# A change to a kernel

A Trainium2 kernel in raw Bass. Each change is traced through the code before it is run; then its result is given, and at the end why.

## The inputs

From the reference program:

~~~python
kernel_name = 'mk_sandwich_d1_jaxref_r8_6d38cf'
~~~

The reference program's inputs, by name, type and shape:

~~~text
L0_attn_x: float32 [4, 1024, 256]
L0_attn_wq: float32 [256, 2048]
L0_attn_wk: float32 [256, 512]
L0_attn_wv: float32 [256, 64]
L0_attn_wo: float32 [256, 256]
L0_ffn_w_up_q: int32 [1024, 256]
L0_ffn_w_up_scale: float32 [1024, 4]
L0_ffn_b_up: float32 [1024]
L0_ffn_w_up_lora_a: float32 [256, 16]
L0_ffn_w_up_lora_b: float32 [16, 1024]
L0_ffn_w_down_q: int32 [256, 1024]
L0_ffn_w_down_scale: float32 [256, 16]
L0_ffn_b_down: float32 [256]
L0_ffn_w_down_lora_a: float32 [1024, 16]
L0_ffn_w_down_lora_b: float32 [16, 256]
~~~

## The kernel

This version passes the check below. Parts that the changes do not touch are left out, as marked.

~~~python
from contextlib import ExitStack
import numpy as np
import concourse.bass as bass
from concourse import mybir
F32 = mybir.dt.float32
F32R = mybir.dt.float32r
F16 = mybir.dt.float16
BF16 = mybir.dt.bfloat16
I32 = mybir.dt.int32
ALU = mybir.AluOpType
ACT = mybir.ActivationFunctionType
AX_X = mybir.AxisListType.X
P = 128
B, S, D = 4, 1024, 256
NH, NG, DQK, DV = 16, 4, 128, 16
REP = NH // NG
WIN, FRONT = 64, 32
HID, RANK = 1024, 16
QBLK = 64
THETA = 10000.0
EPS = 1e-5
CH = 512
NC = B * S // CH
HALVES = S // CH
KC = D // P
HC = HID // P
BLK = CH // WIN
KEYS = 2 * WIN + FRONT
SLOTS = NG * BLK // 2
VP = 3 * (DV + 1)
PSCALE = 2.0 ** 14
MASKED = -1e30
ROPES = NG * (REP + 1)
ROPE_ORDER = ([("k", 0)] + [("q", 0, h) for h in range(REP)] + [("k", 1), ("k", 2)]
              + [("q", g, h) for g in (1, 2) for h in range(REP)] + [("k", 3)]
              + [("q", 3, h) for h in range(REP)])
ROPE_AT = {tile: n for n, tile in enumerate(ROPE_ORDER)}
PER_CHUNK = {"rope": ROPES, "vt": 1, "vw": 1, "vf": 1, "ot": 2, "wo": 2, "xa": 2, "up": 8,
             "down": 2, "xn": 2, "wt": 3, "wu": 4, "wd": 4}
def rope(*tile):
    return ("rope", ROPE_AT[tile])
NOW, NEXT, LAST, SETUP = 0, 1, -1, "setup"
JOBS = {
    0: [(NOW, rope("q", 1, 0)), (NOW, rope("q", 1, 1))],
    1: [(NOW, ("vw", 0)), (NOW, ("vf", 0)), (NOW, rope("q", 1, 2))],
    2: [(NOW, rope("q", 1, 3))],
    3: [(LAST, ("ot", 0)), (LAST, ("ot", 1))],
    4: [(LAST, ("wo", 0)), (LAST, ("wo", 1)), (NOW, rope("q", 2, 0))],
    5: [(NOW, rope("q", 2, 1)), (NOW, rope("q", 2, 2))],
    6: [(NOW, rope("q", 2, 3)), (NOW, rope("k", 3))],
    7: [(LAST, ("xa", 0)), (LAST, ("xa", 1))],
    8: [(LAST, ("up", 0)), (NOW, rope("q", 3, 0)), (LAST, ("up", 1)), (NOW, rope("q", 3, 1))],
    9: [(LAST, ("up", 2)), (NOW, rope("q", 3, 2)), (LAST, ("up", 3)), (NOW, rope("q", 3, 3))],
    10: [(NEXT, ("xn", 0)), (NEXT, ("xn", 1)), (LAST, ("down", 0))],
    11: [(LAST, ("up", 4)), (LAST, ("up", 5)), (NEXT, rope("k", 0))],
    12: [(LAST, ("up", 6)), (LAST, ("up", 7)), (NEXT, rope("q", 0, 0))],
    13: [(NEXT, rope("q", 0, 1)), (NEXT, rope("q", 0, 2))],
    14: [(NEXT, rope("q", 0, 3)), (LAST, ("down", 1))],
    15: [(NEXT, ("vt", 0)), (NEXT, rope("k", 1)), (NEXT, rope("k", 2))],
}
SETUP_JOBS = {3: [("wt", 0), ("wt", 1), ("wt", 2)], 5: [("wu", 0)], 6: [("wu", 1)], 7: [("wu", 2)],
              8: [("wu", 3)], 10: [("wd", 0)], 11: [("wd", 1)], 12: [("wd", 2)], 13: [("wd", 3)]}
PROLOGUE = [(NEXT, ("xn", 0)), (NEXT, ("xn", 1)), (NEXT, rope("k", 0))] + [
    (NEXT, rope("q", 0, h)) for h in range(REP)] + [
    (NEXT, ("vt", 0)), (NEXT, rope("k", 1)), (NEXT, rope("k", 2))]
EPILOGUE = [(LAST, ("ot", 0)), (LAST, ("ot", 1)), (LAST, ("wo", 0)), (LAST, ("wo", 1)),
            (LAST, ("xa", 0)), (LAST, ("xa", 1))] + [(LAST, ("up", n)) for n in range(4)] + [
            (LAST, ("down", 0))] + [(LAST, ("up", n)) for n in range(4, 8)] + [(LAST, ("down", 1))]
FLUSH = (3, 7, 10, 15)
BANKS = 3
LN = 5
FIRST, MIDDLE, FINAL = "first", "middle", "final"
def jobs_of(body, slot):
    found = [j for j in JOBS[slot] if not (body == FIRST and j[0] == LAST)
             and not (body == FINAL and j[0] == NEXT)]
    if body == FIRST:
        found = [(SETUP, j) for j in SETUP_JOBS.get(slot, [])] + found
    return found
def plan_banks(jobs, before):
    n, plan = len(jobs), []
    held = dict(enumerate(before))
    for i, job in enumerate(jobs):
        bank = (i - n) % BANKS
        plan.append((job, bank, held.get(bank)))
        held[bank] = job
    return plan, [held[b] for b in range(BANKS)]
def older(jobs):
    return [(label if label == SETUP else label - 1, job) for label, job in jobs]
def build(nc, x, wq, wk, wv, wo, up_q, up_scale, b_up, up_a, up_b, down_q, down_scale, b_down,
          down_a, down_b, tables, mask01, mask2, ident32, ident16, out):
    ctx = ExitStack()
    with ctx:
        def sb(name, shape, dt=F32):
            return ctx.enter_context(nc.sbuf_tensor(name, shape, dt))
        def sem(name):
            return ctx.enter_context(nc.semaphore(name))
# ... lines 97 to 101 left out
        wdn_hl = [sb(f"wdn_{p}", [P, HC, D], F32R) for p in "hl"]
# ... lines 103 to 105 left out
        bdn = sb("bdn", [P, D])
# ... lines 107 to 111 left out
        xa = sb("xa", [P, 4, D])
# ... lines 113 to 118 left out
        vt = sb("vt", [4 * DV, WIN + CH])
# ... lines 120 to 132 left out
        x2_hl = [sb(f"x2_{p}", [P, HC, CH // 2], F32R) for p in "hl"]
# ... lines 134 to 136 left out
        yo = scratch[:, 2048:3072].rearrange("p (t d) -> p t d", t=4)
# ... lines 138 to 156 left out
        ring = [ctx.enter_context(nc.psum_tensor(f"ring{b}", [P, CH], F32)) for b in range(BANKS)]
        ps_s = ctx.enter_context(nc.psum_tensor("ps_s", [P, 2, 512], F32))
        ps_t = ctx.enter_context(nc.psum_tensor("ps_t", [P, 1024], F32))
        ps_v = ctx.enter_context(nc.psum_tensor("ps_v", [P, 512], F32))
        done = {k: sem(f"{k}_done") for k in PER_CHUNK}
        high = {k: sem(f"{k}_high") for k in ("xn", "ot", "xa", "wu", "wd", "vw", "vf")}
        taken = {k: sem(f"{k}_taken") for k in PER_CHUNK}
# ... lines 164 to 180 left out
        ln_step = [sem(f"ln{i}_steps") for i in range(4)]
# ... lines 182 to 186 left out
        x2l_done = sem("hidden_low_done")
        y_norm = sem("network_normalised")
        x1_free = sem("x1_free")
        stored = [sem(f"stored{i}") for i in range(2)]
# ... lines 191 to 203 left out
        WSEQ = ["wk", "wq0", "wv", "wq1", "wq2", "wq3", "wo"]
        x_v = x.rearrange("b (c t p) d -> (b c) p t d", p=P, t=4)
        out_v = out.rearrange("b (c f t p) d -> (b c) f p t d", p=P, f=2, t=2)
        def count(c, label, kind, n):
            if label == SETUP:
                return n + 1
            per = PER_CHUNK[kind]
            return c * per + (label * per + n + 1)
        def half_of(c, label):
            return (c + label) % HALVES
        def sets(c, n):
            return c * SLOTS + (n + 1)
        def over_chunks(e, body_of):
            body_of(0, FIRST)
            with e.Fori(1, NC - 1) as c:
                body_of(c, MIDDLE)
            body_of(NC - 1, FINAL)
        def planned(body):
            jobs = [j for n in range(SLOTS) for j in jobs_of(body, n)]
            plan, tail = plan_banks(jobs, older(PROLOGUE[-BANKS:]))
            by_slot, at = [], 0
            for n in range(SLOTS):
                k = len(jobs_of(body, n))
                by_slot.append(plan[at:at + k])
                at += k
            return by_slot, tail
# ... lines 230 to 232 left out
        def held(e, q, value):
            e.wait_ge(q, value)
            e.sem_inc(gates[e.engine], 1)
# ... lines 236 to 238 left out
            def load_x(c, waited):
                if waited:
                    sp.wait_ge(done["xn"], count(c, NOW, "xn", 1))
                    sp.dma_start(xa[:, :, :], x_v[bass.ds(c + 1, 1)].rearrange("a p t d -> p (a t) d")).then_inc(ld_x, 16)
                else:
                    sp.dma_start(xa[:, :, :], x_v[0]).then_inc(ld_x, 16)
            def load_tables(c, label):
                src = tables[bass.ds(half_of(c, label), 1)] if not isinstance(c, int) else \
                    tables[half_of(c, label):half_of(c, label) + 1]
                sp.dma_start(cs[:, :, :], src.rearrange("a p t n -> p (a t) n")).then_inc(ld_cs, 16)
            def load_masks(c, label):
                src = mask01[bass.ds(half_of(c, label), 1)] if not isinstance(c, int) else \
                    mask01[half_of(c, label):half_of(c, label) + 1]
                sp.dma_start(m01[:, :, :], src.rearrange("a p t n -> p (a t) n")).then_inc(ld_m, 16)
            def load_wq(g):
                if g >= 2:
                    sp.wait_ge(w_lo, WSEQ.index(f"wq{g - 2}") + 1)
                sp.dma_start(wq_st[:, g % 2, :, :],
                             wq.rearrange("(k p) n -> p k n", p=P)[:, :, g * 512:(g + 1) * 512]
                             ).then_inc(ld_w[f"wq{g}"], 16)
            def store(c, f):
                sp.wait_ge(x1_free, c * 2 + (f - 2 + 2))
                at = out_v[bass.ds(c - 1, 1), f].rearrange("a p t d -> p (a t) d")
                sp.dma_start(at, yo[:, 2 * f:2 * f + 2, :]).then_inc(stored[f], 16)
# ... lines 263 to 287 left out
            def setup_loads_late():
                sp.wait_ge(w_lo, len(WSEQ))
                sp.dma_start(deq.bitcast(I32).rearrange("p (k n) -> p k n", k=HC),
                             up_q.rearrange("(k p) n -> p k n", p=P)).then_inc(ld_w["upq"], 16)
                sp.wait_ge(padded, 1)
                sp.dma_start(upb_st[0:RANK, :], up_b).then_inc(ld_w["rank"], 16)
                sp.dma_start(dnb_st[0:RANK, :], down_b).then_inc(ld_w["rank"], 16)
            def setup_loads_last():
                sp.wait_ge(done["wu"], 4)
                sp.dma_start(deq.bitcast(I32).rearrange("p (k n) -> p k n", k=KC),
                             down_q.rearrange("(k p) n -> p k n", p=P)).then_inc(ld_w["downq"], 16)
            def body_of(c, body):
                if body != FINAL:
                    load_x(c, True)
                if body == FIRST:
                    setup_loads_late()
                    setup_loads_last()
                else:
                    sp.wait_ge(x1_free, c * 2 - 1)
                    sp.dma_start(x1, x_v[bass.ds(c - 1, 1)].rearrange("a p t d -> p (a t) d")
                                 ).then_inc(ld_x1, 16)
                if body != FINAL:
                    sp.wait_ge(taken["rope"], count(c, NOW, "rope", ROPES - 1))
                    sp.wait_ge(sin_done, count(c, NOW, "rope", ROPES - 1))
                    load_tables(c, NEXT)
                if body != FIRST:
                    store(c, 0)
                if body != FINAL:
                    sp.wait_ge(s_done, sets(c, SLOTS - 4))
                    load_masks(c, NEXT)
                if body != FIRST:
                    store(c, 1)
# ... lines 320 to 328 left out
        def _(pe):
            PASSES = ((0, 0), (0, 1), (1, 0))
            def claim(c, before):
                if before is not None:
                    label, (kind, n) = before
                    held(pe, taken[kind], count(c, label, kind, n))
# ... lines 335 to 354 left out
            def transposes(c, m, body):
                pe.wait_ge(exp_done, sets(c, m))
                if body != FIRST or m:
                    pe.wait_ge(pl_done, sets(c, m - 1))
                for k in range(4):
                    pe.transpose(ps_t[:, k * P:(k + 1) * P], prob[:, k, 0:P], id32[:, :])
                pe.wait_ge(pf_done, sets(c, m))
                pe.transpose(ps_t[:, 4 * P:5 * P], pfront[:, :], id32[:, :]).then_inc(t_done, 1)
# ... lines 363 to 384 left out
            def three_passes(to, terms, start=True):
                for i, (a, b) in enumerate(terms):
                    for j, (pa, pb) in enumerate(PASSES):
                        mm = pe.matmul(to, a[pa], b[pb], start=start and i == 0 and j == 0,
                                       stop=i == len(terms) - 1 and j == len(PASSES) - 1)
                return mm
            def job(c, plan):
# ... lines 392 to 429 left out
                elif kind == "wo":
                    if n == 0:
                        pe.wait_ge(taken["ot"], count(c, label, "ot", 1))
                    for i in range(2):
                        t = 2 * n + i
# ... lines 435 to 441 left out
                elif kind == "up":
                    if n == 0:
                        pe.wait_ge(taken["xa"], count(c, label, "xa", 1))
                    f, h0 = n // 4, 2 * (n % 4)
                    for i in range(2):
                        at = (h0 + i) * P
                        mm = three_passes(to[:, i * 256:(i + 1) * 256],
                                          [([w[:, k, at:at + P] for w in wup_hl],
                                            [o[:, k, f * 256:(f + 1) * 256] for o in ot_hl]) for k in range(KC)])
                elif kind == "down":
                    pe.wait_ge(x2l_done, count(c, label, "up", 4 * n + 3))
                    for i in range(2):
                        mm = three_passes(to[:, i * D:(i + 1) * D],
                                          [([o[:, k, i * P:(i + 1) * P] for o in x2_hl], [w[:, k, :] for w in wdn_hl])
                                           for k in range(HC)])
                elif kind == "wt":
                    pe.wait_ge(ld_w["small"], 96)
                    blocks = [upa_st[:, k, :] for k in range(KC)] if n == 0 else \
                        [dna_st[:, 4 * (n - 1) + k, :] for k in range(4)]
                    for i, a in enumerate(blocks):
                        mm = pe.transpose(to[0:RANK, i * P:(i + 1) * P], a, id32[:, :])
                elif kind == "wu":
                    if n == 0:
                        pe.wait_ge(taken["wt"], 3)
                        pe.wait_ge(ld_w["rank"], 32)
                        pe.wait_ge(deq_done, 1)
# ... lines 468 to 474 left out
                elif kind == "wd":
                    if n == 0:
                        pe.wait_ge(deq_done, 2)
                    for i in range(2):
# ... lines 479 to 481 left out
                        for o in range(KC):
                            t = deq.rearrange("p (k n) -> p k n", k=KC)[:, o, h * P:(h + 1) * P]
                            mm = pe.matmul(to[:, i * D + o * P:i * D + (o + 1) * P], t, id32[:, :],
                                           start=False, stop=True, skip_group_check=True)
                mm.then_inc(done[kind], 1)
            def body_of(c, body):
                slots, _ = planned(body)
                for n in range(SLOTS):
                    scores(c, n, body)
                    if body != FIRST or n >= 1:
                        transposes(c, n - 1, body)
                    if n == 1 and body != FIRST:
                        values(c, n - 2, body)
                    for plan in slots[n]:
                        job(c, plan)
                    if n >= 2 or (n == 0 and body != FIRST):
                        values(c, n - 2, body)
# ... lines 499 to 506 left out
        def hi_lo(kind, n, bank):
            to = ring[bank][:, :]
            if kind == "xn":
                return [t[:, n, :] for t in xt_hl], to
            if kind == "xa":
                return [t[:, n, :] for t in ot_hl], to
            if kind == "ot":
                return [t[:, :, n * 256:(n + 1) * 256].rearrange("p h (b q) -> p b h q", q=WIN) for t in ot_hl], \
                    to.rearrange("p (b h q) -> p b h q", b=4, h=2)
            if kind == "wu":
                return [t[:, n // 2, (n % 2) * 512:(n % 2 + 1) * 512] for t in wup_hl], to
            return [t[:, 2 * n:2 * n + 2, :] for t in wdn_hl], to.rearrange("p (k n) -> p k n", k=2)
# ... lines 519 to 532 left out
        def _(act):
            def exp(c, n):
                act.wait_ge(max_done, sets(c, n))
                if not (isinstance(c, int) and c == 0 and n == 0):
                    act.wait_ge(t_done, sets(c, n - 1))
                for k in range(4):
                    e = nc.scalar.activation(prob[:, k, :],
                                             ps_s[:, k // 2, (k % 2) * KEYS:(k % 2 + 1) * KEYS],
                                             ACT.Exp, bias=nmax[:, n % 2, k:k + 1])
                e.then_inc(exp_done, 1)
            def prob_high(c, m):
                act.wait_ge(t_done, sets(c, m))
                nc.scalar.activation(p_hl[0][:, m % 2, :], ps_t[:, 0:5 * P], ACT.Copy, scale=PSCALE
                                     ).then_inc(ph_done, 1)
            def split_weight(name):
                i = WSEQ.index(name)
                act.wait_ge(ld_w[name], 32 if name == "wo" else 16)
                for src, parts in weight(name):
                    e = nc.scalar.activation(parts[0], src, ACT.Copy)
                e.then_inc(w_hi, 1)
            def item(c, plan):
                (label, (kind, n)), bank, _ = plan
                ps = ring[bank]
                act.wait_ge(done[kind], count(c, label, kind, n))
                if kind == "rope":
                    if not (isinstance(c, int) and c + label == 0 and n < 2):
                        act.wait_ge(rot_done, count(c, label, kind, n - 2))
                    nc.scalar.activation(turned[0:64, n % 2, :], ps[64:128, :], ACT.Copy)
                    nc.scalar.activation(turned[64:128, n % 2, :], ps[0:64, :], ACT.Copy).then_inc(swapped, 1)
                elif kind == "vt":
                    if isinstance(c, int) and c < 0:
                        act.wait_ge(zeroed, 1)
                    else:
                        nc.scalar.activation(vt[:, 0:WIN], vt[:, CH:CH + WIN], ACT.Copy).then_inc(v_carry, 1)
                        act.wait_ge(v_carry, c + (label + 0))
                    nc.scalar.activation(vtf[:, :].rearrange("p (k n) -> p k n", k=4),
                                         ps[0:64, 0:FRONT].unsqueeze(1).broadcast_to([64, 4, FRONT]), ACT.Copy)
                    nc.scalar.activation(vt[:, WIN:], ps[0:64, :], ACT.Copy).then_inc(taken["vt"], 1)
                elif kind == "vw":
                    nc.scalar.activation(vwin[:, :, :, 0:DV], ps[:, :].rearrange("p (w g d) -> p w g d", g=NG, d=DV),
                                         ACT.Copy).then_inc(high["vw"], 1)
                elif kind == "vf":
                    nc.scalar.activation(vfp[:, 0, :], ps[:, 0:64], ACT.Copy).then_inc(high["vf"], 1)
                elif kind == "wo":
                    act.wait_ge(ln_step[1], count(c, label, "wo", n) * LN)
                    for i in range(2):
                        t = 2 * n + i
                        e = nc.scalar.activation(zn[:, t, :], ps[:, i * D:(i + 1) * D], ACT.Identity,
                                                 bias=nmr[:, 1, t:t + 1], scale=rstd[:, 1, t:t + 1])
                    e.then_inc(taken["wo"], 1)
                elif kind == "up":
                    if n >= 2:
                        act.wait_ge(x2l_done, count(c, label, kind, n - 2))
                    for i in range(2):
                        h = 2 * (n % 4) + i
                        e = nc.scalar.activation(x2f[:, n % 2, i * 256:(i + 1) * 256], ps[:, i * 256:(i + 1) * 256],
                                                 ACT.Relu, bias=bup[:, h:h + 1])
                    e.then_inc(taken["up"], 1)
                elif kind == "wt":
                    act.wait_ge(padded, 1)
                    if n == 0:
                        nc.scalar.activation(upa_t[0:RANK, :], ps[0:RANK, 0:256], ACT.Copy).then_inc(taken["wt"], 1)
                    else:
                        nc.scalar.activation(dna_t[0:RANK, (n - 1) * 512:n * 512], ps[0:RANK, :], ACT.Copy
                                             ).then_inc(taken["wt"], 1)
                else:
                    parts, src = hi_lo(kind, n, bank)
                    nc.scalar.activation(parts[0], src, ACT.Copy).then_inc(high[kind], 1)
            def normalise_y(c, label, n):
                act.wait_ge(ln_step[3], count(c, label, "down", n) * LN)
                for i in range(2):
                    t = 2 * n + i
                    e = nc.scalar.activation(yo[:, t, :], yo[:, t, :], ACT.Identity,
                                             bias=nmr[:, 3, t:t + 1], scale=rstd[:, 3, t:t + 1])
                e.then_inc(y_norm, 1)
            def body_of(c, body):
                slots, _ = planned(body)
                for n in range(SLOTS):
                    exp(c, n)
                    if body != FIRST or n:
                        prob_high(c, n - 1)
                    if n:
                        for (label, (kind, k)), _, _ in slots[n - 1]:
                            if kind == "down":
                                normalise_y(c, label, k)
                    for plan in slots[n]:
                        if plan[0][1][0] != "down":
                            item(c, plan)
            act.wait_ge(ld_w["small"], 96)
            for name in ("wk", "wq0", "wv"):
                split_weight(name)
            for plan in prologue:
                item(-1, plan)
            for name in WSEQ[3:]:
                split_weight(name)
            over_chunks(act, body_of)
            prob_high(NC - 1, SLOTS - 1)
            for plan in epilogue:
                if plan[0][1][0] == "down":
                    normalise_y(NC, LAST, plan[0][1][1])
                else:
                    item(NC, plan)
        @block.vector
        def _(dve):
            V = nc.vector
            def maxima(c, n):
                dve.wait_ge(s_done, sets(c, n))
                V.tensor_reduce(nmax[:, n % 2, :].rearrange("p (b r) -> p b r", b=2),
                                ps_s[:, :, 0:2 * KEYS].rearrange("p b (r k) -> p b r k", r=2),
                                AX_X, ALU.max, negate=True).then_inc(max_done, 1)
            def prob_low(c, m):
                dve.wait_ge(ph_done, sets(c, m))
                V.scalar_tensor_tensor(p_hl[1][:, m % 2, :], ps_t[:, 0:5 * P], PSCALE, p_hl[0][:, m % 2, :],
                                       ALU.mult, ALU.subtract).then_inc(pl_done, 1)
            def sum_parts(c, m, body):
                m = m % SLOTS if m >= 0 else m
                g, s = divmod(m % SLOTS, NG)
                dve.wait_ge(pv_done, sets(c, m))
                if s == 0 and not (body == FIRST and m == 0):
                    dve.wait_ge(o_done, c * NG + (m // NG))
                V.tensor_reduce(osum[:, s, :, :], ps_v[:, 0:4 * VP].rearrange("p (k a n) -> p k n a", k=4, a=3),
                                AX_X, ALU.add).then_inc(os_done, 1)
                if s < NG - 1:
                    return
                dve.wait_ge(os_done, sets(c, m))
                all16 = osum[:, :, :, :].rearrange("p s k n -> p (s k) n")
                V.reciprocal(rsum[:, :].unsqueeze(2), all16[:, :, DV:DV + 1]).then_inc(r_done, 1)
                dve.wait_ge(r_done, c * NG + (m // NG + 1))
                if g == 0 and body != FIRST:
                    dve.wait_ge(done["ot"], count(c, LAST, "ot", 1))
                V.tensor_tensor(oall[:, :, g * 32:(g + 1) * 32].rearrange("p b (r d) -> p b r d", r=2),
                                all16[:, :, 0:DV].rearrange("p (b r) d -> p b r d", r=2),
                                rsum[:, :].rearrange("p (b r) -> p b r", r=2).unsqueeze(3).broadcast_to([P, BLK, 2, DV]),
                                ALU.mult).then_inc(o_done, 1)
            def ln_stats(i, srcs, t0, before):
                q, n = ln_step[i], len(srcs)
                for t, src in enumerate(srcs):
                    e = V.bn_stats(st[:, i, t0 + t, :], src)
                e.then_inc(q, 1)
                held(dve, q, before + 1)
                for t in range(n):
                    e = V.bn_aggr(mv[:, i, t0 + t, :], st[:, i, t0 + t, :])
                e.then_inc(q, 1)
                dve.wait_ge(q, before + 2)
                V.tensor_scalar(vareps[:, i, t0:t0 + n].unsqueeze(2), mv[:, i, t0:t0 + n, 1:2], EPS, None,
                                ALU.add).then_inc(q, 1)
                dve.wait_ge(q, before + 4)
                V.scalar_tensor_tensor(nmr[:, i, t0:t0 + n].unsqueeze(2), mv[:, i, t0:t0 + n, 0:1], -1.0,
                                       rstd[:, i, t0:t0 + n].unsqueeze(2), ALU.mult, ALU.mult).then_inc(q, 1)
            def norm_x(c, label):
                dve.wait_ge(ld_x, c * 16 + 16 * (label + 1))
                ln_stats(0, [xa[:, t, :] for t in range(4)], 0, c * LN + LN * label)
                dve.wait_ge(ln_step[0], c * LN + LN * (label + 1))
                for t in range(4):
                    e = V.tensor_scalar(xa[:, t, :], xa[:, t, :], rstd[:, 0, t:t + 1], nmr[:, 0, t:t + 1],
                                        ALU.mult, ALU.add)
                e.then_inc(xn_done, 1)
            def norm_x1(c, f):
                label = LAST
                dve.wait_ge(x1_done, c * 2 + (2 * label + f + 1))
                before = c * (2 * LN) + (2 * label + f) * LN
                ln_stats(2, [x1[:, 2 * f + i, :] for i in range(2)], 2 * f, before)
                dve.wait_ge(ln_step[2], before + LN)
                for i in range(2):
                    t = 2 * f + i
                    e = V.tensor_scalar(zn[:, t, :], x1[:, t, :], rstd[:, 2, t:t + 1], nmr[:, 2, t:t + 1],
                                        ALU.mult, ALU.add)
                e.then_inc(x1n_done, 1)
            def split_weight(name):
                i = WSEQ.index(name)
                dve.wait_ge(w_hi, i + 1)
                for src, parts in weight(name):
                    e = V.tensor_tensor(parts[1], src, parts[0], ALU.subtract)
                e.then_inc(w_lo, 1)
            def dequant(n):
                q, w = (up_q, down_q)[n], deq.bitcast(I32)
                dve.wait_ge(ld_w[("upq", "downq")[n]], 16)
                dve.wait_ge(ld_w["small"], 96)
                tiles, sc = ((HC, scu), (KC, scd))[n]
                wide = 2048 // tiles
                for k in range(tiles):
                    v = w[:, k * wide:(k + 1) * wide].rearrange("p (b n) -> p b n", n=QBLK)
                    o = deq[:, k * wide:(k + 1) * wide].rearrange("p (b n) -> p b n", n=QBLK)
                    e = V.scalar_tensor_tensor(o, v, -7.5, sc[:, k, :].unsqueeze(2).broadcast_to([P, wide // QBLK, QBLK]),
                                               ALU.add, ALU.mult)
                e.then_inc(deq_done, 1)
            def cosines(c, label, n, bank):
                dve.wait_ge(swapped, count(c, label, "rope", n))
                if n == 0:
                    dve.wait_ge(ld_cs, c * 16 + 16 * (label + 1))
                if not (isinstance(c, int) and c + label == 0 and n < 2):
                    dve.wait_ge(rot_done, count(c, label, "rope", n - 2))
                V.tensor_tensor(straight[:, n % 2, :], ring[bank][:, :], cs[:, 0, :], ALU.mult
                                ).then_inc(taken["rope"], 1)
# ... lines 727 to 765 left out
            def item(c, plan):
                (label, (kind, n)), bank, _ = plan
                ps = ring[bank]
                if kind == "rope":
                    cosines(c, label, n, bank)
                elif kind in ("xn", "ot", "xa", "wu", "wd"):
                    dve.wait_ge(high[kind], count(c, label, kind, n))
                    parts, src = hi_lo(kind, n, bank)
                    V.tensor_tensor(parts[1], src, parts[0], ALU.subtract).then_inc(taken[kind], 1)
                elif kind == "vw":
                    b = c * 7
                    dve.wait_ge(high["vw"], count(c, label, kind, n))
                    if not (isinstance(c, int) and c == 0):
                        dve.wait_ge(v_step, b)
                    else:
                        dve.wait_ge(zeroed, 1)
                    rest = vrest.rearrange("p (w g d) -> p w g d", g=NG, d=DV)
                    part = [vwin[:, :, :, i * (DV + 1):i * (DV + 1) + DV] for i in range(3)]
                    V.tensor_tensor(rest, ps[:, :].rearrange("p (w g d) -> p w g d", g=NG, d=DV), part[0],
                                    ALU.subtract).then_inc(taken["vw"], 1)
                    dve.wait_ge(taken["vw"], count(c, label, kind, n))
                    V.tensor_copy(part[1], rest).then_inc(v_step, 1)
                    dve.wait_ge(v_step, b + 1)
                    V.tensor_tensor(part[2], rest, part[1], ALU.subtract).then_inc(v_step, 1)
                elif kind == "vf":
                    b = c * 7
                    dve.wait_ge(high["vf"], count(c, label, kind, n))
                    V.tensor_tensor(vfrest[:, :], ps[:, 0:64], vfp[:, 0, :], ALU.subtract).then_inc(taken["vf"], 1)
                    dve.wait_ge(taken["vf"], count(c, label, kind, n))
                    V.tensor_copy(vfp[:, 1, :], vfrest[:, :]).then_inc(v_step, 1)
                    dve.wait_ge(v_step, b + 3)
                    V.tensor_tensor(vfp[:, 2, :], vfrest[:, :], vfp[:, 1, :], ALU.subtract).then_inc(v_step, 1)
                    dve.wait_ge(v_step, b + 4)
                    half = half_of(c, label)
                    for t in range(4):
                        rows = slice(32 * t, 32 * t + 32)
                        if isinstance(c, int):
                            to = vdiag[rows, half, :, t * VP:(t + 1) * VP]
                        else:
                            to = vdiag[rows, bass.ds(half, 1), :, t * VP:(t + 1) * VP].rearrange("p a g n -> p (a g) n")
                        e = V.tensor_scalar(to.rearrange("p g (a n) -> p g a n", a=3)[:, :, :, 0:DV],
                                            vfp[rows, :, :].rearrange("p a (g d) -> p g a d", g=NG), 1.0, None, ALU.mult)
                    e.then_inc(v_step, 3)
                elif kind == "wo":
                    dve.wait_ge(done["wo"], count(c, label, kind, n))
                    ln_stats(1, [ps[:, i * D:(i + 1) * D] for i in range(2)], 2 * n, count(c, label, kind, n - 1) * LN)
                elif kind == "up":
                    dve.wait_ge(taken["up"], count(c, label, kind, n))
                    V.tensor_copy(x2_hl[0][:, 2 * (n % 4):2 * (n % 4) + 2, :],
                                  x2f[:, n % 2, :].rearrange("p (k n) -> p k n", k=2)).then_inc(x2h_done, 1)
                elif kind == "down":
                    dve.wait_ge(done["down"], count(c, label, kind, n))
                    dve.wait_ge(stored[n], c * 16 + (16 * label + 16))
                    V.tensor_tensor(yo[:, 2 * n:2 * n + 2, :], ps[:, :].rearrange("p (k n) -> p k n", k=2),
                                    bdn[:, :].unsqueeze(1).broadcast_to([P, 2, D]), ALU.add).then_inc(taken["down"], 1)
                    dve.wait_ge(taken["down"], count(c, label, kind, n))
                    ln_stats(3, [yo[:, 2 * n + i, :] for i in range(2)], 2 * n, count(c, label, kind, n - 1) * LN)
            waiting = []
            def flush(c):
                if waiting:
                    rotate(c, *waiting.pop())
            def items(c, plans):
                for plan in plans:
                    label, (kind, n) = plan[0]
                    item(c, plan)
                    if kind == "rope":
                        flush(c)
                        waiting.append((label, n))
            def body_of(c, body):
                waiting[:] = [(NOW, ROPE_AT[("k", 2)])]
                slots, _ = planned(body)
                for n in range(SLOTS):
                    maxima(c, n)
                    if body != FIRST or n:
                        prob_low(c, n - 1)
                    if n in FLUSH:
                        flush(c)
                    if n == 5 and body != FINAL:
                        norm_x(c, NEXT)
                    if n == 6 and body != FIRST:
                        norm_x1(c, 0)
                        norm_x1(c, 1)
                    if body == FIRST and n == 4:
                        dequant(0)
                    if body == FIRST and n == 9:
                        dequant(1)
                    if body != FIRST and n == 1:
                        sum_parts(c, n - 2, body)
                    items(c, slots[n])
                    if n >= 2 or (n == 0 and body != FIRST):
                        sum_parts(c, n - 2, body)
                if body == FIRST:
                    dve.wait_ge(done["wd"], 4)
                    dve.sem_inc(x1_free, 1)
            V.memset(vwin[:, :, :, :], 0.0).then_inc(fill_step, 1)
            dve.wait_ge(fill_step, 1)
            V.memset(vwin[:, :, :, DV:DV + 1], 1.0)
            V.memset(minus_half[:, :], -0.5)
            V.memset(vdiag[:, :, :, :], 0.0)
            V.memset(vt[:, 0:WIN], 0.0).then_inc(fill_step, 1)
            dve.wait_ge(fill_step, 2)
            for t in range(4):
# ... lines 868 to 870 left out
            for name in ("wk", "wq0", "wv"):
                split_weight(name)
            items(-1, prologue)
            for name in WSEQ[3:]:
                split_weight(name)
            over_chunks(dve, body_of)
            prob_low(NC - 1, SLOTS - 1)
            sum_parts(NC - 1, SLOTS - 2, FINAL)
            sum_parts(NC - 1, SLOTS - 1, FINAL)
            for plan in epilogue:
                item(NC, plan)
                if plan[0][1] == ("wo", 1):
                    norm_x1(NC, 0)
                    norm_x1(NC, 1)
        @block.gpsimd
        def _(pool):
            G = nc.gpsimd
            def item(c, plan):
                label, (kind, n) = plan[0]
                if kind == "rope":
                    pool.wait_ge(swapped, count(c, label, "rope", n))
                    if n == 0:
                        pool.wait_ge(ld_cs, c * 16 + 16 * (label + 1))
                    G.tensor_tensor(turned[:, n % 2, :], turned[:, n % 2, :], cs[:, 1, :], ALU.mult
                                    ).then_inc(sin_done, 1)
                elif kind == "up":
                    pool.wait_ge(x2h_done, count(c, label, kind, n))
                    k = 2 * (n % 4)
                    G.tensor_tensor(x2_hl[1][:, k:k + 2, :], x2f[:, n % 2, :].rearrange("p (k n) -> p k n", k=2),
                                    x2_hl[0][:, k:k + 2, :], ALU.subtract).then_inc(x2l_done, 1)
                elif kind == "down":
                    power(3, 2 * n, 2, count(c, label, kind, n - 1) * LN)
                elif kind == "wo":
                    power(1, 2 * n, 2, count(c, label, kind, n - 1) * LN)
                    if n == 0:
                        pool.wait_ge(ld_x1, c * 16 + 16 * (label + 1))
                    pool.wait_ge(taken["wo"], count(c, label, kind, n))
                    G.tensor_tensor(x1[:, 2 * n:2 * n + 2, :], x1[:, 2 * n:2 * n + 2, :], zn[:, 2 * n:2 * n + 2, :],
                                    ALU.add).then_inc(x1_done, 1)
            def power(i, t0, n, before):
                pool.wait_ge(ln_step[i], before + 3)
                G.tensor_tensor(rstd[:, i, t0:t0 + n], vareps[:, i, t0:t0 + n], minus_half[:, 0:n], ALU.pow
                                ).then_inc(ln_step[i], 1)
            def power_x(c, label):
                power(0, 0, 4, c * LN + LN * label)
            def power_x1(c):
                for f in range(2):
                    power(2, 2 * f, 2, c * (2 * LN) + (2 * LAST + f) * LN)
            def gather_front(c, n):
                pool.wait_ge(exp_done, sets(c, n))
                if not (isinstance(c, int) and c == 0 and n == 0):
                    pool.wait_ge(t_done, sets(c, n - 1))
                pool.sem_inc(gates[pool.engine], 1)
                G.tensor_copy(pfront[:, :].rearrange("p (k n) -> p k n", k=4), prob[:, :, P:KEYS]
                              ).then_inc(pf_done, 1)
            def finish(c, label, n):
                pool.wait_ge(y_norm, count(c, label, "down", n))
                G.tensor_tensor(yo[:, 2 * n:2 * n + 2, :], yo[:, 2 * n:2 * n + 2, :], x1[:, 2 * n:2 * n + 2, :],
                                ALU.add).then_inc(x1_free, 1)
            def body_of(c, body):
                slots, _ = planned(body)
                for n in range(SLOTS):
                    gather_front(c, n)
                    if body == FIRST and n == 2:
                        pool.wait_ge(w_lo, len(WSEQ))
                        pool.wait_ge(v_step, 3)
                        G.memset(scratch[:, 2048:4608], 0.0).then_inc(padded, 1)
                    if n:
                        for (label, (kind, k)), _, _ in slots[n - 1]:
                            if kind == "down":
                                finish(c, label, k)
                    if n == 5 and body != FINAL:
                        power_x(c, NEXT)
                    if n == 6 and body != FIRST:
                        power_x1(c)
                    for plan in slots[n]:
                        item(c, plan)
            pool.wait_ge(zeroed, 1)
            power_x(-1, NEXT)
            for plan in prologue:
                item(-1, plan)
            over_chunks(pool, body_of)
            for plan in epilogue:
                item(NC, plan)
                if plan[0][1] == ("wo", 1):
                    power_x1(NC)
                if plan[0][1][0] == "down":
                    finish(NC, LAST, plan[0][1][1])
def constants():
    freq = (1.0 / THETA ** (np.arange(0, DQK, 2)[:DQK // 2].astype(np.float32) / DQK)).astype(np.float32)
    ang = np.outer(np.arange(S, dtype=np.float32), freq).T
    scale = np.float32(float(DQK) ** -0.25)
    cos, sin = np.cos(ang) * scale, np.sin(ang) * scale
    tables = np.stack([np.concatenate([cos, cos]), np.concatenate([-sin, sin])], 1)
    tables = tables.reshape(P, 2, HALVES, CH).transpose(2, 0, 1, 3)
    q = np.arange(P) % WIN
    half_masks = []
    for blk in range(3):
        row = WIN * blk + q[:, None]
        band_keys = WIN * (blk - 1) + np.arange(2 * WIN)[None, :]
        band = (band_keys >= 0) & (band_keys <= row) & (band_keys > row - WIN)
        front_keys = np.arange(FRONT)[None, :]
        front = front_keys <= row - WIN
        ok = np.concatenate([band, front], 1)
        half_masks.append(np.tile(np.where(ok, 0.0, MASKED), (1, 2)))
    mask01 = np.stack([np.stack([half_masks[0], half_masks[1]], 1), np.stack([half_masks[2]] * 2, 1)])
    return (np.ascontiguousarray(tables, dtype=np.float32), mask01, half_masks[2], np.eye(P))
_INS = ["L0_attn_x", "L0_attn_wq", "L0_attn_wk", "L0_attn_wv", "L0_attn_wo", "L0_ffn_w_up_q",
        "L0_ffn_w_up_scale", "L0_ffn_b_up", "L0_ffn_w_up_lora_a", "L0_ffn_w_up_lora_b", "L0_ffn_w_down_q",
        "L0_ffn_w_down_scale", "L0_ffn_b_down", "L0_ffn_w_down_lora_a", "L0_ffn_w_down_lora_b"]
def kernel(**inputs):
# ... lines 982 to 989 left out
    args = [nc.dram_tensor(f"in_{k}", a.shape, mybir.dt.from_np(a.dtype), kind="ExternalInput").ap()
            for k, a in arrays.items()]
    out = nc.dram_tensor("out", (B, S, D), F32, kind="ExternalOutput").ap()
# ... lines 993 to 996 left out
~~~

## The check

Each version is built for the chip and then run in the instruction-level simulator with its race detector on. The run must end, and the outputs must be finite and agree with the reference within bounds. A version can fail by a data race, a semaphore race, a deadlock, NaN or inf, wrong values, a read of memory that it has not written, or a refusal by the build. The simulator fills memory that was never written with NaN and refuses most reads of bytes that still belong to an earlier tile. The race detector takes semaphore waits and drains, with what follows from them, as order. Queue order serves between TensorE's matmuls and transposes, except in the row-tile case below; on another engine it does not order a compute instruction's write after an earlier compute instruction's read, whatever the distance. It also counts as data races, when nothing orders them, two engines on one PSUM bank and 32-partition quadrant, reads included; two matmuls from different row tiles of one tiling mode into one bank and quadrant; and two Pool instructions in which different Q7 cores both read or both write the same 16 partitions, the cores being counted from each operand's start partition. A wait on an engine's compute instruction covers its earlier compute instructions. Most reads of SBUF or PSUM bytes last written under another tensor's name are refused, padding included.

## Change 1, to the kernel above

~~~diff
--- before.py
+++ after.py
@@ -31,42 +31,39 @@
 PSCALE = 2.0 ** 14
 MASKED = -1e30
 ROPES = NG * (REP + 1)
-ROPE_ORDER = ([("k", 0)] + [("q", 0, h) for h in range(REP)] + [("k", 1), ("k", 2)]
-              + [("q", g, h) for g in (1, 2) for h in range(REP)] + [("k", 3)]
-              + [("q", 3, h) for h in range(REP)])
+ROPE_ORDER = ([("k", 0)] + [("q", 0, h) for h in range(REP)] + [("k", 1)] + [("q", 1, h) for h in range(REP)]
+              + [("k", 2)] + [("q", 2, h) for h in range(REP)] + [("k", 3)] + [("q", 3, h) for h in range(REP)])
 ROPE_AT = {tile: n for n, tile in enumerate(ROPE_ORDER)}
 PER_CHUNK = {"rope": ROPES, "vt": 1, "vw": 1, "vf": 1, "ot": 2, "wo": 2, "xa": 2, "up": 8,
-             "down": 2, "xn": 2, "wt": 3, "wu": 4, "wd": 4}
+             "down": 4, "xn": 2, "wt": 3, "wu": 4, "wd": 4}
 def rope(*tile):
     return ("rope", ROPE_AT[tile])
 NOW, NEXT, LAST, SETUP = 0, 1, -1, "setup"
 JOBS = {
     0: [(NOW, rope("q", 1, 0)), (NOW, rope("q", 1, 1))],
     1: [(NOW, ("vw", 0)), (NOW, ("vf", 0)), (NOW, rope("q", 1, 2))],
-    2: [(NOW, rope("q", 1, 3))],
-    3: [(LAST, ("ot", 0)), (LAST, ("ot", 1))],
-    4: [(LAST, ("wo", 0)), (LAST, ("wo", 1)), (NOW, rope("q", 2, 0))],
-    5: [(NOW, rope("q", 2, 1)), (NOW, rope("q", 2, 2))],
-    6: [(NOW, rope("q", 2, 3)), (NOW, rope("k", 3))],
-    7: [(LAST, ("xa", 0)), (LAST, ("xa", 1))],
-    8: [(LAST, ("up", 0)), (NOW, rope("q", 3, 0)), (LAST, ("up", 1)), (NOW, rope("q", 3, 1))],
-    9: [(LAST, ("up", 2)), (NOW, rope("q", 3, 2)), (LAST, ("up", 3)), (NOW, rope("q", 3, 3))],
-    10: [(NEXT, ("xn", 0)), (NEXT, ("xn", 1)), (LAST, ("down", 0))],
-    11: [(LAST, ("up", 4)), (LAST, ("up", 5)), (NEXT, rope("k", 0))],
-    12: [(LAST, ("up", 6)), (LAST, ("up", 7)), (NEXT, rope("q", 0, 0))],
-    13: [(NEXT, rope("q", 0, 1)), (NEXT, rope("q", 0, 2))],
-    14: [(NEXT, rope("q", 0, 3)), (LAST, ("down", 1))],
-    15: [(NEXT, ("vt", 0)), (NEXT, rope("k", 1)), (NEXT, rope("k", 2))],
+    2: [(NOW, rope("q", 1, 3)), (LAST, ("ot", 0)), (LAST, ("ot", 1))],
+    3: [(LAST, ("wo", 0)), (LAST, ("wo", 1)), (NOW, rope("k", 2))],
+    4: [(NOW, rope("q", 2, 0)), (NOW, rope("q", 2, 1))],
+    5: [(NOW, rope("q", 2, 2)), (LAST, ("xa", 0)), (LAST, ("xa", 1)), (NOW, rope("q", 2, 3))],
+    6: [(LAST, ("up", 0)), (LAST, ("up", 1)), (NOW, rope("k", 3))],
+    7: [(LAST, ("up", 2)), (LAST, ("up", 3))],
+    8: [(NOW, rope("q", 3, 0)), (NOW, rope("q", 3, 1)), (NOW, rope("q", 3, 2))],
+    9: [(NOW, rope("q", 3, 3)), (LAST, ("down", 0))],
+    10: [(NEXT, ("xn", 0)), (NEXT, ("xn", 1)), (LAST, ("down", 1))],
+    11: [(NEXT, rope("k", 0)), (LAST, ("up", 4)), (LAST, ("up", 5))],
+    12: [(NEXT, rope("q", 0, 0)), (LAST, ("up", 6)), (LAST, ("up", 7))],
+    13: [(NEXT, rope("q", 0, 1)), (LAST, ("down", 2))],
+    14: [(NEXT, rope("q", 0, 2)), (LAST, ("down", 3))],
+    15: [(NEXT, rope("q", 0, 3)), (NEXT, ("vt", 0)), (NEXT, rope("k", 1))],
 }
 SETUP_JOBS = {3: [("wt", 0), ("wt", 1), ("wt", 2)], 5: [("wu", 0)], 6: [("wu", 1)], 7: [("wu", 2)],
               8: [("wu", 3)], 10: [("wd", 0)], 11: [("wd", 1)], 12: [("wd", 2)], 13: [("wd", 3)]}
 PROLOGUE = [(NEXT, ("xn", 0)), (NEXT, ("xn", 1)), (NEXT, rope("k", 0))] + [
-    (NEXT, rope("q", 0, h)) for h in range(REP)] + [
-    (NEXT, ("vt", 0)), (NEXT, rope("k", 1)), (NEXT, rope("k", 2))]
-EPILOGUE = [(LAST, ("ot", 0)), (LAST, ("ot", 1)), (LAST, ("wo", 0)), (LAST, ("wo", 1)),
-            (LAST, ("xa", 0)), (LAST, ("xa", 1))] + [(LAST, ("up", n)) for n in range(4)] + [
-            (LAST, ("down", 0))] + [(LAST, ("up", n)) for n in range(4, 8)] + [(LAST, ("down", 1))]
-FLUSH = (3, 7, 10, 15)
+    (NEXT, rope("q", 0, h)) for h in range(REP)] + [(NEXT, ("vt", 0)), (NEXT, rope("k", 1))]
+EPILOGUE = [(LAST, (kind, n)) for kind, n in [("ot", 0), ("ot", 1), ("wo", 0), ("wo", 1), ("xa", 0), ("xa", 1)]
+            + [("up", n) for n in range(4)] + [("down", 0), ("down", 1)]
+            + [("up", n) for n in range(4, 8)] + [("down", 2), ("down", 3)]]
 BANKS = 3
 LN = 5
 FIRST, MIDDLE, FINAL = "first", "middle", "final"
@@ -449,11 +446,10 @@
                                           [([w[:, k, at:at + P] for w in wup_hl],
                                             [o[:, k, f * 256:(f + 1) * 256] for o in ot_hl]) for k in range(KC)])
                 elif kind == "down":
-                    pe.wait_ge(x2l_done, count(c, label, "up", 4 * n + 3))
-                    for i in range(2):
-                        mm = three_passes(to[:, i * D:(i + 1) * D],
-                                          [([o[:, k, i * P:(i + 1) * P] for o in x2_hl], [w[:, k, :] for w in wdn_hl])
-                                           for k in range(HC)])
+                    pe.wait_ge(x2l_done, count(c, label, "up", 4 * (n // 2) + 3))
+                    i = n % 2
+                    mm = three_passes(to[:, 0:D], [([o[:, k, i * P:(i + 1) * P] for o in x2_hl],
+                                                    [w[:, k, :] for w in wdn_hl]) for k in range(HC)])
                 elif kind == "wt":
                     pe.wait_ge(ld_w["small"], 96)
                     blocks = [upa_st[:, k, :] for k in range(KC)] if n == 0 else \
@@ -599,7 +595,7 @@
                     parts, src = hi_lo(kind, n, bank)
                     nc.scalar.activation(parts[0], src, ACT.Copy).then_inc(high[kind], 1)
             def normalise_y(c, label, n):
-                act.wait_ge(ln_step[3], count(c, label, "down", n) * LN)
+                act.wait_ge(ln_step[3], c * (2 * LN) + (2 * label + n + 1) * LN)
                 for i in range(2):
                     t = 2 * n + i
                     e = nc.scalar.activation(yo[:, t, :], yo[:, t, :], ACT.Identity,
@@ -613,8 +609,8 @@
                         prob_high(c, n - 1)
                     if n:
                         for (label, (kind, k)), _, _ in slots[n - 1]:
-                            if kind == "down":
-                                normalise_y(c, label, k)
+                            if kind == "down" and k % 2:
+                                normalise_y(c, label, k // 2)
                     for plan in slots[n]:
                         if plan[0][1][0] != "down":
                             item(c, plan)
@@ -628,10 +624,11 @@
             over_chunks(act, body_of)
             prob_high(NC - 1, SLOTS - 1)
             for plan in epilogue:
-                if plan[0][1][0] == "down":
-                    normalise_y(NC, LAST, plan[0][1][1])
-                else:
+                kind, n = plan[0][1]
+                if kind != "down":
                     item(NC, plan)
+                elif n % 2:
+                    normalise_y(NC, LAST, n // 2)
         @block.vector
         def _(dve):
             V = nc.vector
@@ -815,11 +812,13 @@
                                   x2f[:, n % 2, :].rearrange("p (k n) -> p k n", k=2)).then_inc(x2h_done, 1)
                 elif kind == "down":
                     dve.wait_ge(done["down"], count(c, label, kind, n))
-                    dve.wait_ge(stored[n], c * 16 + (16 * label + 16))
-                    V.tensor_tensor(yo[:, 2 * n:2 * n + 2, :], ps[:, :].rearrange("p (k n) -> p k n", k=2),
-                                    bdn[:, :].unsqueeze(1).broadcast_to([P, 2, D]), ALU.add).then_inc(taken["down"], 1)
-                    dve.wait_ge(taken["down"], count(c, label, kind, n))
-                    ln_stats(3, [yo[:, 2 * n + i, :] for i in range(2)], 2 * n, count(c, label, kind, n - 1) * LN)
+                    f, i = divmod(n, 2)
+                    if i == 0:
+                        dve.wait_ge(stored[f], c * 16 + (16 * label + 16))
+                    V.tensor_tensor(yo[:, n, :], ps[:, 0:D], bdn[:, :], ALU.add).then_inc(taken["down"], 1)
+                    if i == 1:
+                        dve.wait_ge(taken["down"], count(c, label, kind, n))
+                        ln_stats(3, [yo[:, 2 * f + i, :] for i in range(2)], 2 * f, c * (2 * LN) + (2 * label + f) * LN)
             waiting = []
             def flush(c):
                 if waiting:
@@ -832,28 +831,24 @@
                         flush(c)
                         waiting.append((label, n))
             def body_of(c, body):
-                waiting[:] = [(NOW, ROPE_AT[("k", 2)])]
+                waiting[:] = [(NOW, ROPE_AT[("k", 1)])]
                 slots, _ = planned(body)
                 for n in range(SLOTS):
                     maxima(c, n)
                     if body != FIRST or n:
                         prob_low(c, n - 1)
-                    if n in FLUSH:
-                        flush(c)
-                    if n == 5 and body != FINAL:
+                    if body != FIRST or n >= 3:
+                        sum_parts(c, n - 3, body)
+                    if n == 7 and body != FINAL:
                         norm_x(c, NEXT)
-                    if n == 6 and body != FIRST:
-                        norm_x1(c, 0)
-                        norm_x1(c, 1)
                     if body == FIRST and n == 4:
                         dequant(0)
                     if body == FIRST and n == 9:
                         dequant(1)
-                    if body != FIRST and n == 1:
-                        sum_parts(c, n - 2, body)
                     items(c, slots[n])
-                    if n >= 2 or (n == 0 and body != FIRST):
-                        sum_parts(c, n - 2, body)
+                    if n == 4 and body != FIRST:
+                        norm_x1(c, 0)
+                        norm_x1(c, 1)
                 if body == FIRST:
                     dve.wait_ge(done["wd"], 4)
                     dve.sem_inc(x1_free, 1)
@@ -874,6 +869,7 @@
             for name in WSEQ[3:]:
                 split_weight(name)
             over_chunks(dve, body_of)
+            sum_parts(NC - 1, SLOTS - 3, FINAL)
             prob_low(NC - 1, SLOTS - 1)
             sum_parts(NC - 1, SLOTS - 2, FINAL)
             sum_parts(NC - 1, SLOTS - 1, FINAL)
@@ -898,8 +894,8 @@
                     k = 2 * (n % 4)
                     G.tensor_tensor(x2_hl[1][:, k:k + 2, :], x2f[:, n % 2, :].rearrange("p (k n) -> p k n", k=2),
                                     x2_hl[0][:, k:k + 2, :], ALU.subtract).then_inc(x2l_done, 1)
-                elif kind == "down":
-                    power(3, 2 * n, 2, count(c, label, kind, n - 1) * LN)
+                elif kind == "down" and n % 2:
+                    power(3, n - 1, 2, c * (2 * LN) + (2 * label + n // 2) * LN)
                 elif kind == "wo":
                     power(1, 2 * n, 2, count(c, label, kind, n - 1) * LN)
                     if n == 0:
@@ -924,7 +920,7 @@
                 G.tensor_copy(pfront[:, :].rearrange("p (k n) -> p k n", k=4), prob[:, :, P:KEYS]
                               ).then_inc(pf_done, 1)
             def finish(c, label, n):
-                pool.wait_ge(y_norm, count(c, label, "down", n))
+                pool.wait_ge(y_norm, c * 2 + (2 * label + n + 1))
                 G.tensor_tensor(yo[:, 2 * n:2 * n + 2, :], yo[:, 2 * n:2 * n + 2, :], x1[:, 2 * n:2 * n + 2, :],
                                 ALU.add).then_inc(x1_free, 1)
             def body_of(c, body):
@@ -937,14 +933,14 @@
                         G.memset(scratch[:, 2048:4608], 0.0).then_inc(padded, 1)
                     if n:
                         for (label, (kind, k)), _, _ in slots[n - 1]:
-                            if kind == "down":
-                                finish(c, label, k)
-                    if n == 5 and body != FINAL:
+                            if kind == "down" and k % 2:
+                                finish(c, label, k // 2)
+                    if n == 7 and body != FINAL:
                         power_x(c, NEXT)
-                    if n == 6 and body != FIRST:
-                        power_x1(c)
                     for plan in slots[n]:
                         item(c, plan)
+                    if n == 4 and body != FIRST:
+                        power_x1(c)
             pool.wait_ge(zeroed, 1)
             power_x(-1, NEXT)
             for plan in prologue:
@@ -954,8 +950,9 @@
                 item(NC, plan)
                 if plan[0][1] == ("wo", 1):
                     power_x1(NC)
-                if plan[0][1][0] == "down":
-                    finish(NC, LAST, plan[0][1][1])
+                kind, n = plan[0][1]
+                if kind == "down" and n % 2:
+                    finish(NC, LAST, n // 2)
 def constants():
     freq = (1.0 / THETA ** (np.arange(0, DQK, 2)[:DQK // 2].astype(np.float32) / DQK)).astype(np.float32)
     ang = np.outer(np.arange(S, dtype=np.float32), freq).T
~~~

### Trace

1. The hunks, in order.
   - ROPE_ORDER puts k2 before the q2 tiles. "down" becomes 4 per chunk. JOBS, PROLOGUE and EPILOGUE are rewritten, and `FLUSH = (3, 7, 10, 15)` is deleted.
   - PE `down`: one 256-column product per job into `to[:, 0:D]`, with the `x2l_done` index at `4 * (n // 2) + 3`.
   - ACT `normalise_y`: `ln_step[3]` is counted by pairs and called only after odd downs, in the body and in the epilogue.
   - DVE `down`: one `yo` tile per job, `stored[f]` waited on the even job, statistics on the odd one.
   - DVE body: first `waiting` is k1, the `FLUSH` calls are gone, `sum_parts` runs as n-3 before the items, norm_x moves to slot 7, and norm_x1 follows the items of slot 4. One extra trailing `sum_parts`.
   - Pool: `power(3, n - 1, ...)` on odd downs, `finish` and `y_norm` by pairs, power_x at slot 7, power_x1 after the items of slot 4, epilogue by pairs.

2. Sizes. NC = 4*1024/512 = 8, BLK = 8, SLOTS = 4*8/2 = 16, ROPES = 20. Four slots per group follow from `divmod(m % SLOTS, NG)`. ROPE_ORDER is now k0=0, q0=1..4, k1=5, q1=6..9, k2=10, q2=11..14, k3=15, q3=16..19. Job order: prologue 0..5; slots 0 to 2 give 6..9; slot 3 gives 10; slot 4 gives 11, 12; slot 5 gives 13, 14; slot 6 gives 15; slot 8 gives 16..18; slot 9 gives 19; slots 11 to 15 give NEXT 0..5. The indices are contiguous, so the counts stay in issue order.

3. Banks. Do body boundaries agree? The last three jobs of a middle body are q(0,3), vt, k1, which are also the last three of PROLOGUE, and `planned` passes `older(PROLOGUE[-BANKS:])`. With `(i - n) % BANKS` they occupy banks 0, 1, 2 in both. Agreement holds.

4. Down split. Middle c=1, LAST: `count(1, LAST, "down", n)` = 4 + (-4+n+1) = n+1. Thus done and taken wait for 1, 2, 3, 4. PE waits on `x2l_done` for up 3 on n=0,1 and up 7 on n=2,3. DVE writes `yo[:, 0]`, then `yo[:, 1]`; on n=1 it waits for taken = 2, which covers its earlier write too, then runs statistics with before = 10 + (-2+0)*5 = 0. Pool power waits at 0+3, ACT at 10+(-2+0+1)*5 = 5. On n=3 before = 5 and ACT waits for 10. `finish` waits for y_norm at 2+(-2+0+1) = 1, then 2. x1_free still gains two per chunk, as `store` expects. Pair arithmetic is consistent.

5. Can up 4 overwrite x2 while down 1 reads it? DVE's copy waits `taken["up"]`, ACT's part waits `done["up"]` for up 4, and PE issues up 4 in slot 11 after down 1 in slot 10. The Trainium skill states that MATMULs start and complete in program order, so that done count covers down 1's reads. Pool's low half follows `x2h_done`. This is ordered.

6. Moved norms. Slot 3 wo on Pool raises `x1_done`; DVE norm_x1 comes after the slot 4 items and Pool power_x1 likewise, so neither needs the other's later code. xa in slot 5 follows. For norm_x in slot 7, Pool's power_x precedes its slot 7 items, while DVE has already issued maxima(7) and its slot 6 items. No cycle shows there.

7. sum_parts. At middle slots 0, 1, 2 it handles m = -3, -2, -1. PE issues values(-2) in slot 0 and values(-1) in slot 1 before its jobs. The m=-1 sum gives the previous chunk's last `o_done` before DVE's slot 2 ot items. The g=0 overwrite of `oall` occurs at m=3, slot 6, after `done["ot"]` of slot 2. The trailing calls cover 13, 14 and 15 once each, since FINAL ends with m=12. Nothing is lost.

8. Rotations with `FLUSH` gone. `items` does `item`, `flush(c)`, then `waiting.append((label, n))`: each rope's rotation is emitted only when the next rope arrives. Does a next rope always arrive before its scores? Middle body: the initial k1 is flushed by 6 in slot 0; q(1,3)=9 by k2 in slot 3, ahead of slot 4's group; q(2,3)=14 by k3 in slot 6, ahead of slot 8; q(3,3)=19 by NEXT k0 in slot 11, ahead of slot 12. k1 left waiting in slot 15 is re-seeded by `waiting[:] = [(NOW, ROPE_AT[("k", 1)])]`. FIRST has the same ropes, so both bodies are served.

9. FINAL, c=7: `jobs_of` drops NEXT through `not (body == FINAL and j[0] == NEXT)`. The ropes of slots 11 to 15 vanish. Slot 9 is q(3,3), whose `flush` emits rotate 18, then 19 is appended. No rope follows. The old body called `flush(c)` at slot 10; that call is removed. EPILOGUE holds no rope, and after `over_chunks` only sum_parts, prob_low, item and norm_x1 are called. Rotation 19 of chunk 7 is therefore never emitted. Its absolute number is `count(7, NOW, "rope", 19)` = 140+20 = 160, while emitted rotations end at 159.

10. Who needs it? Slots 12 to 15 score group 3, heads including q(3,3). The bodies of `scores` and `rotate` are left out, so the exact wait is unseen. The printed `rot_done` waits in ACT and DVE treat it as the completion count of `rotate`. DVE's rotated q is read by TensorE, another engine, and the check demands an order for that; the unchanged `scores` of the version that passes likely waits on what rotate 19 signals. That count cannot come in chunk 7. PE then stops in slot 12, s_done never reaches `sets(7, 12)`, DVE stops in `maxima(7, 12)`, ACT in `exp`, Pool in `gather_front`. Finite stale q would be the alternative only if such a wait were absent.

11. Weighing. The banks, pair counts, x2 reuse and moved norms close. The missing last flush is certain on every schedule, and nothing printed supplies the rotation later. The forecast is a hang in the last chunk at the first scores of group 3, with wrong values as the distant second.

Verdict before the run: it deadlocks (chance of passing: 4 in 100).

### Result

The version deadlocked.

~~~text
DeadlockException: Deadlock detected!
simulate(): machine quiescent with 13 timeline(s) still parked — deadlock:
  The program has branches, so an instruction said to be still to come may never run.
  Core 0: PE is stuck at I-2646 (EventSemaphore, just before kernel.py:344): tiles_rotated (Sem135) is 159 and must be >= 160. Everything found on this core that adds to it has run; DVE I-5536 (TensorTensor, kernel.py:733) is the last in program order.
  Core 0: PL is stuck at I-6244 (EventSemaphore, just before kernel.py:920): exp_done (Sem139) is 124 and must be >= 125. ACT I-4041 (Activation, kernel.py:535) would add 1, but comes 4 instructions after I-4037, where ACT is stuck; 3 more instructions would add to it.
  C
~~~

## Trying a fix

Step 9 found this fault, and step 10 its reader: the PE line's `tiles_rotated` 159 against 160 is the missing rotation 19 of chunk 7. The PL line fits slot 12: `exp_done` is 124 where `sets(7, 12)` asks for 125. The message is cut after PL.

~~~diff
--- before.py
+++ after.py
@@ -840,4 +840,6 @@
                     if body != FIRST or n >= 3:
                         sum_parts(c, n - 3, body)
+                    if n == 10 and body == FINAL:
+                        flush(c)
                     if n == 7 and body != FINAL:
                         norm_x(c, NEXT)
~~~

In `FINAL`, slot 9 leaves rope 19 in `waiting`; the new call emits it in slot 10, before PE needs count 160 in slot 12. Its Pool product belongs to slot 9, so no later work is needed. Other bodies keep their order, and no count is doubled because `flush` pops the entry. The left-out `rotate` had this place in the passing version. The remaining risk is a race or a fault in the epilogue that the stall hid. Chance of passing: 82 in 100.

The patched version passed the check.

The run confirms that the missing rotation was the only thing the check still refused; the patched version was not run on a chip. The patch cures the fault: the added call acts only in `FINAL`, where it issues rotation 19; it leaves the other bodies' order alone and gives up no part of the change. The message reports PE's wait for 160. That this wait belongs to slot 12 is inferred from the `exp_done` count, because `scores` and `rotate` are left out.

## Why change 1 failed

The deciding rule comes from the code and the message: a wait for a count can pass only if enough increments are issued to reach it, and this must hold for the wait in every body that has it, the peeled last one included. Before the change, the `FLUSH` call at slot 10 supplied the increment of rotation 19 without needing another rope; the earlier bodies of the failing version had NEXT k0 in slot 11. A chip would hang as well: the Trainium skill's page on debugging hangs lists an unsatisfiable semaphore wait as a usual cause.

The trace in hindsight. Step 9 decided it, by counting what the last body emits. Step 10 rested on the left-out `scores` and `rotate`; the message settles that PE does wait for the count it inferred, and so excludes finite stale q. Its Pool stop is confirmed. ACT is shown stuck just before the activations of `exp`, but not on which of its waits, and the printed part does not name DVE's stop. The patched version passes, which supports steps 3 to 7 in the simulator only.

To carry over. When a software-pipelined loop loses its explicit flushes and relies on the next item to push out the previous one, check the peeled last body, where the next item is filtered out, and count emitted increments against the final wait.
